# Order of the PE instructions inside one pipelined attention and frequency-mix step: max and side transposes, query and projection products

A Trainium2 kernel in raw Bass, reviewed for correctness before it was run.

## The reference

~~~python
import numpy as np
import jax
import jax.numpy as jnp
def _softmax(x, axis=-1):
    return jax.nn.softmax(x, axis=axis)
def _gelu(x):
    return jax.nn.gelu(x, approximate=True)
def _silu(x):
    return jax.nn.silu(x)
def _sigmoid(x):
    return jax.nn.sigmoid(x)
def _layernorm(x, axis=-1, eps=1e-05):
    m = jnp.mean(x, axis=axis, keepdims=True)
    v = jnp.var(x, axis=axis, keepdims=True)
    return (x - m) / jnp.sqrt(v + eps)
def _scatter_add(tgt, idx, src, axis=0):
    return tgt.at[idx].add(src)
def _segment_sum(src, seg, n):
    return jax.ops.segment_sum(src, seg, n)
kernel_name = 'mk_audio_tower_d1_tok_aud1d1024_r4_da87fd'
def setup_inputs(seed: int=0):
    np.random.seed(seed)
    _w = jnp.asarray
    def _rec_inputs():
        import jax
        import jax.numpy as jnp
        _rk = jax.random.key(seed)
        x = -9.80646e-05 + 1.00041 * jax.random.normal(jax.random.fold_in(_rk, 1), (32, 1024), jnp.float32)
        return x
    x = _rec_inputs()
    def _L0_tok_setup():
        import jax, jax.numpy as jnp
        import numpy as np
        P = 16
        key = jax.random.key(seed)
        ks = jax.random.split(key, 7)
        B, L = (128, 1024)
        I, H = (512, 256)
        F = 2 * P
        s_in = 1.0 / np.sqrt(F)
        s_mid = 1.0 / np.sqrt(I)
        return {'x': jax.random.normal(ks[0], (B, L), jnp.float32), 'W_h': jax.random.normal(ks[1], (I, F), jnp.float32) * s_in, 'b_h': jax.random.normal(ks[2], (I,), jnp.float32) * s_in, 'W_o': jax.random.normal(ks[3], (H, I), jnp.float32) * s_mid, 'b_o': jax.random.normal(ks[4], (H,), jnp.float32) * s_mid, 'W_r': jax.random.normal(ks[5], (H, F), jnp.float32) * s_in, 'b_r': jax.random.normal(ks[6], (H,), jnp.float32) * s_in}
    _L0_tok_all = _L0_tok_setup()
    _L0_tok_in = {k: v for k, v in _L0_tok_all.items() if k in ('W_h', 'b_h', 'W_o', 'b_o', 'W_r', 'b_r')}
    del _L0_tok_all
    def _L0_attn_setup():
        import jax, jax.numpy as jnp
        import numpy as np
        import math
        B, S, E, H = (2, 512, 256, 16)
        D = E // H
        key = jax.random.key(seed)
        ks = jax.random.split(key, 5)
        scale_p = 1.0 / math.sqrt(D)
        return {'x': jax.random.normal(ks[0], (B, S, E), dtype=jnp.float32), 'Wq': jax.random.normal(ks[1], (D, D), dtype=jnp.float32) * scale_p, 'Wk': jax.random.normal(ks[2], (D, D), dtype=jnp.float32) * scale_p, 'Wv': jax.random.normal(ks[3], (D, D), dtype=jnp.float32) * scale_p, 'W_out': jax.random.normal(ks[4], (E, E), dtype=jnp.float32) * (1.0 / math.sqrt(E)), 'b_out': jnp.zeros((E,), dtype=jnp.float32)}
    _L0_attn_all = _L0_attn_setup()
    _L0_attn_in = {k: v for k, v in _L0_attn_all.items() if k in ('Wq', 'Wk', 'Wv', 'W_out', 'b_out')}
    del _L0_attn_all
    def _L0_ffn_setup():
        import jax, jax.numpy as jnp
        import numpy as np
        B, N, D = (4, 512, 256)
        SPARSITY = 0.01
        key = jax.random.key(seed)
        k1, k2, k3 = jax.random.split(key, 3)
        x = jax.random.normal(k1, (B, N, D), dtype=jnp.float32)
        spatial = jax.random.normal(k2, (D, D), dtype=jnp.float32) * 0.02
        freq = jnp.fft.fft(spatial, axis=-1)
        k = int(D * SPARSITY)
        mag = jnp.abs(freq)
        kth = jax.lax.top_k(mag, k)[0][:, -1:]
        w_sparse = jnp.where(mag >= kth, freq, 0.0 + 0j)
        bias = jax.random.normal(k3, (D,), dtype=jnp.float32) * 0.01
        return {'x': x, 'w_freq_real': jnp.real(w_sparse).astype(jnp.float32), 'w_freq_imag': jnp.imag(w_sparse).astype(jnp.float32), 'bias': bias}
    _L0_ffn_all = _L0_ffn_setup()
    _L0_ffn_in = {k: v for k, v in _L0_ffn_all.items() if k in ('w_freq_real', 'w_freq_imag', 'bias')}
    del _L0_ffn_all
    return {'x': x, 'L0_tok_W_h': _L0_tok_in['W_h'], 'L0_tok_b_h': _L0_tok_in['b_h'], 'L0_tok_W_o': _L0_tok_in['W_o'], 'L0_tok_b_o': _L0_tok_in['b_o'], 'L0_tok_W_r': _L0_tok_in['W_r'], 'L0_tok_b_r': _L0_tok_in['b_r'], 'L0_attn_Wq': _L0_attn_in['Wq'], 'L0_attn_Wk': _L0_attn_in['Wk'], 'L0_attn_Wv': _L0_attn_in['Wv'], 'L0_attn_W_out': _L0_attn_in['W_out'], 'L0_attn_b_out': _L0_attn_in['b_out'], 'L0_ffn_w_freq_real': _L0_ffn_in['w_freq_real'], 'L0_ffn_w_freq_imag': _L0_ffn_in['w_freq_imag'], 'L0_ffn_bias': _L0_ffn_in['bias']}
def reference(x, L0_tok_W_h, L0_tok_b_h, L0_tok_W_o, L0_tok_b_o, L0_tok_W_r, L0_tok_b_r, L0_attn_Wq, L0_attn_Wk, L0_attn_Wv, L0_attn_W_out, L0_attn_b_out, L0_ffn_w_freq_real, L0_ffn_w_freq_imag, L0_ffn_bias):
    import jax
    import jax.numpy as jnp
    def _L0_tok_ref(x, W_h, b_h, W_o, b_o, W_r, b_r):
        import jax, jax.numpy as jnp
        import numpy as np
        P = 16
        B, L = x.shape
        pad = -L % P
        mask = jnp.ones_like(x)
        if pad > 0:
            x = jnp.pad(x, ((0, 0), (pad, 0)))
            mask = jnp.pad(mask, ((0, 0), (pad, 0)))
        xp = x.reshape(B, -1, P)
        mp = mask.reshape(B, -1, P)
        x_cat = jnp.concatenate([xp, mp], axis=-1)
        hid = jax.nn.silu(jnp.einsum('bnf,if->bni', x_cat, W_h) + b_h)
        out = jnp.einsum('bni,hi->bnh', hid, W_o) + b_o
        res = jnp.einsum('bnf,hf->bnh', x_cat, W_r) + b_r
        return out + res
    def _L0_attn_ref(x, Wq, Wk, Wv, W_out, b_out):
        import jax, jax.numpy as jnp
        import numpy as np
        import math
        B, S, E, H = (2, 512, 256, 16)
        D = E // H
        b, s, e = x.shape
        xh = x.reshape(b, s, H, D)
        q = jnp.einsum('bshd,ed->bshe', xh, Wq)
        k = jnp.einsum('bshd,ed->bshe', xh, Wk)
        v = jnp.einsum('bshd,ed->bshe', xh, Wv)
        energy = jnp.einsum('bqhd,bkhd->bhqk', q, k) / jnp.sqrt(jnp.float32(e))
        attn = jax.nn.softmax(energy, axis=-1)
        out = jnp.einsum('bhqk,bkhd->bqhd', attn, v).reshape(b, s, e)
        return out @ W_out.T + b_out
    def _L0_ffn_ref(x, w_freq_real, w_freq_imag, bias):
        import jax, jax.numpy as jnp
        import numpy as np
        B, N, D = (4, 512, 256)
        SPARSITY = 0.01
        w = jax.lax.complex(w_freq_real, w_freq_imag)
        x_freq = jnp.fft.fft(x, axis=-1)
        y_freq = jnp.einsum('bnd,do->bno', x_freq, w)
        y = jnp.real(jnp.fft.ifft(y_freq, axis=-1))
        return y + bias
    h = _L0_tok_ref(x, L0_tok_W_h, L0_tok_b_h, L0_tok_W_o, L0_tok_b_o, L0_tok_W_r, L0_tok_b_r)
    h = h + _L0_attn_ref(_layernorm(h, axis=-1), L0_attn_Wq, L0_attn_Wk, L0_attn_Wv, L0_attn_W_out, L0_attn_b_out)
    h = h + _L0_ffn_ref(_layernorm(h, axis=-1), L0_ffn_w_freq_real, L0_ffn_w_freq_imag, L0_ffn_bias)
    return h
_drawn_inputs = setup_inputs
def setup_inputs(seed=0):
    import zlib
    import numpy as np
    out = dict(_drawn_inputs(seed))
    spreads = {'L0_attn_b_out': (0.0, 0.1)}
    factors = {'L0_ffn_bias': 8.0}
    for name, (base, spread) in spreads.items():
        noise = np.random.default_rng([zlib.crc32(name.encode()), seed]).standard_normal(out[name].shape)
        drawn = base * np.exp(spread * noise) if base else spread * noise
        out[name] = jnp.asarray(drawn.astype(out[name].dtype))
    for name, factor in factors.items():
        out[name] = (out[name] * factor).astype(out[name].dtype)
    return out
~~~

## The kernel before

This version passed the check below.

Parts that the change does not touch are left out, as marked.

~~~python
from contextlib import ExitStack
import concourse.bass as bass
import numpy as np
from concourse import mybir
F32 = mybir.dt.float32
BF16 = mybir.dt.bfloat16
F32R = mybir.dt.float32r
ALU = mybir.AluOpType
ACT = mybir.ActivationFunctionType
AX_X = mybir.AxisListType.X
P = 128
BATCH, LENGTH = 32, 1024
PATCH = 16
TOK = LENGTH // PATCH
TERMS = 6
TERM = PATCH + 1
STACK = TERMS * TERM
HID = 512
NC = HID // P
D = 256
HEADS, HD = 16, 16
T = BATCH * TOK // P
GROUP = 4
HALF = D // P
HEAD = 4
QUADS = 4
AWAKE_FIRST, AWAKE_NEXT = 8, 1
WHOLE_ON = 14
WHOLE_SIDE = 14
EPS = 1e-5
def launch_constants():
# ... lines 32 to 38 left out
    parity = (np.stack([r // HD % 2, r // HD % 2, r // TOK, r // TOK, r % 4 // 2, r % 4 // 2], 1)
              == [0, 1, 0, 1, 0, 1]).astype(np.float32)
# ... lines 41 to 51 left out
FOLDED = np.concatenate([np.arange(P), [P], np.arange(D - 1, P, -1)])
def audio_tower_kernel(nc, a, out):
    with ExitStack() as ctx:
        def sb(name, shape, dtype=F32):
            return ctx.enter_context(nc.sbuf_tensor(name, shape, dtype))
        def sem(name):
            return ctx.enter_context(nc.semaphore(name))
# ... lines 59 to 146 left out
        bank = [ctx.enter_context(nc.psum_tensor(f"bank{i}", [P, 512], F32)) for i in range(8)]
        bank16 = [b[:].bitcast(BF16) for b in bank]
        HID_BANK, MIX_BANK = (0, 1), (6, 5)
        WO_BANK = (2, 3)
        WR_BANK = 7
        VALUE_BANK, HALFWAY_BANK, MIXW_BANK = 2, 3, 7
        X_BANK, PV_BANK, MAX_BANK, PROJ_BANK = 4, 5, 6, 7
        FREQ_BANK, SIDE_BANK, QUERY_BANK = PROJ_BANK, MAX_BANK, X_BANK
        LAST_SUMS_BANK, LAST_PROJ_BANK, LAST_FREQ_BANK = X_BANK, X_BANK, 0
# ... lines 156 to 217 left out
        X_SLOTS = (slice(0, 3), slice(3, 5), slice(5, 6))
        W_SLOTS = (slice(1, 6, 2), slice(2, 5, 2), slice(0, 1))
# ... lines 220 to 388 left out
        def _(pool):
# ... lines 390 to 531 left out
            EARLY = T // 2 + 2
# ... lines 533 to 810 left out
        def _(pe):
# ... lines 812 to 854 left out
                                 start=(t >= 2), stop=(t == 0))
                if t == 0:
                    last.then_inc(mix_done, 1)
            def mix(t, par):
                pe.wait_ge(h_copied, t - 1)
                skipped(t, par)
                pe.wait_ge(hi_done, t + 1)
                leading(t, par, wo_hi, range(NC))
                leading(t, par, wo_lo, range(NC))
                pe.wait_ge(lo_done, t + 1)
                remaining(t, par)
            pe.wait_ge(w_copied, 1)
            pe.wait_ge(x_copied, 1)
            hidden(0, 0)
            pe.wait_ge(ident_loaded, 16)
            pe.wait_ge(wo_loaded, 16)
            turn_wo(0)
            hidden(1, 1)
            turn_wo(1)
            pe.wait_ge(hi_done, 1)
            pe.wait_ge(x_copied, 2)
            pe.wait_ge(wo_led, 1)
            leading(0, 0, wo_hi, (0, 1))
            pe.wait_ge(wo_copied, 1)
            leading(0, 0, wo_hi, (2, 3))
            pe.wait_ge(lo_done, 1)
            remaining(0, 0)
            pe.wait_ge(wr_placed, 3)
            for c in range(HALF):
                last = pe.transpose(bank16[WR_BANK][:, c * P:(c + 1) * P], w_terms[:, NC + c, :], ident16[:])
            last.then_inc(wr_turned, 1)
            hidden(2, 0)
            pe.wait_ge(hi_done, 2)
            leading(1, 1, wo_hi, range(NC))
            pe.wait_ge(wo_split, 2)
            leading(0, 0, wo_lo, range(NC))
            pe.wait_ge(wr_copied, 1)
            skipped(0, 0)
            leading(1, 1, wo_lo, range(NC))
            skipped(1, 1)
            pe.wait_ge(lo_done, 2)
            remaining(1, 1)
            def small_products():
                pe.wait_ge(reps_set, 2)
                pe.matmul(bank[4][:, 0:P], wrep[:, 0, :], wrep[:, 1, :], start=True, stop=True).then_inc(small_done, 1)
                pe.matmul(bank[4][:, P:2 * P], erep[:], wrep[:, 2, :], start=True, stop=True).then_inc(small_done, 1)
            def turn_wout():
                pe.wait_ge(wout_loaded, 16)
                for c in range(HALF):
                    for k in range(HALF):
                        last = pe.transpose(bank[2 + c][:, k * P:(k + 1) * P], wout_raw[:, k, c * P:(c + 1) * P], ident[:])
                    last.then_inc(wout_turned, 1)
            def scores_inputs(t):
                pe.wait_ge(xzT_copied, 2 * (t + 1))
                pe.wait_ge(q_copied, t + 1)
            def scores(t):
                for half in range(HALF):
                    for b in range(2):
                        for j in range(QUADS):
                            rows32 = slice(32 * j, 32 * j + 32)
                            last = pe.matmul(bank[j][TOK * b:TOK * b + TOK, half * P:(half + 1) * P],
                                             qT[t % 3][rows32, half, TOK * b:TOK * b + TOK],
                                             xzT[t % 3][rows32, 2 * half + b, :, :].rearrange("p e k -> p (e k)"),
                                             start=True, stop=True)
                            if half == HALF - 1 and b == 1:
                                last.then_inc(scores_done, 1)
            def keyed_scores(t):
                for half in range(HALF):
                    for b in range(2):
                        for j in range(QUADS):
                            rows32 = slice(32 * j, 32 * j + 32)
                            at0 = D + half * P + TOK * b
                            for e in range(2):
                                pe.matmul(bank[j][TOK * e:TOK * e + TOK, at0:at0 + TOK],
                                          xzT[t % 3][rows32, 2 * half + b, e, :],
                                          qT[t % 3][rows32, half, TOK * b:TOK * b + TOK],
                                          start=(half == 0 and b == 0), stop=False, skip_group_check=True)
            def take_max(t):
                pe.wait_ge(max_copied, HALF * (t + 1))
                if t == 0:
                    pe.wait_ge(minus_set, 1)
                for j in range(QUADS):
                    rows32 = slice(32 * j, 32 * j + 32)
                    pe.matmul(bank[j][:, D:2 * D], minus_rows[rows32, :],
                              maxT[rows32, :, :].rearrange("p h q -> p (h q)"),
                              start=False, stop=True, skip_group_check=True).then_inc(keyed_done, 1)
            def turn_max(t):
                pe.wait_ge(max_lo_set, t + 1)
                if t == 0:
                    pe.wait_ge(h_copied, T - 1)
                pe.transpose(bank[MAX_BANK][:, 0:P], max_terms[:].rearrange("p j r -> p (j r)").bitcast(F32),
                             ident[:]).then_inc(max_turned, 1)
            def turn_side(t):
                pe.wait_ge(h2_done, t + 1)
                if t == T - 1:
                    pe.wait_ge(side_copied, t)
                for half in range(HALF):
                    last = pe.transpose(bank[SIDE_BANK][:, D + half * P:D + (half + 1) * P],
                                        h2[t % 2][:, half * P:(half + 1) * P], ident[:])
                last.then_inc(side_turned, 1)
            def weigh(t):
                pe.wait_ge(exp_done, QUADS * (t + 1))
                pe.wait_ge(xblk_same, t + 1)
                pe.wait_ge(xblk_crossed[t % 2], 32 * (t // 2 + 1))
                if t == 0:
                    pe.wait_ge(h_copied, T)
                sums = bank[LAST_SUMS_BANK if t == T - 1 else PV_BANK]
                for j in range(QUADS):
                    last = pe.matmul(sums[32 * j:32 * j + 32, D:2 * D], pair_ones[:], pT[:, j, :], start=True, stop=True)
                if t == T - 1:
                    last.then_inc(last_sums_done, 1)
                for half in range(HALF):
                    for b in range(2):
                        cols = slice(half * P + TOK * b, half * P + TOK * (b + 1))
                        for j in range(QUADS):
                            last = pe.matmul(bank[PV_BANK][32 * j:32 * j + 32, cols],
                                             xblk[t % 2][:, b, half * P + 32 * j:half * P + 32 * j + 32],
                                             pT[:, j, cols], start=True, stop=True)
                last.then_inc(pv_done, 1)
            def mix_freq(t):
                pe.wait_ge(side_copied, t + 1)
                if t == 0:
                    pe.wait_ge(mix_split, 1)
                if t >= 1:
                    pe.wait_ge(y_set, t)
                for half in range(HALF):
                    for w in (mix_hi, mix_lo):
                        pe.matmul(bank[FREQ_BANK][:, D:2 * D], side_hi[:, half * P:(half + 1) * P], w[:, half, :],
                                  start=(half == 0 and w is mix_hi), stop=False)
                pe.wait_ge(side_lo_set, t + 1)
                for half in range(HALF):
                    last = pe.matmul(bank[FREQ_BANK][:, D:2 * D], side_lo[:, half * P:(half + 1) * P], mix_hi[:, half, :],
                                     start=False, stop=(half == HALF - 1))
                last.then_inc(freq_done, 1)
            def mix_freq_whole(t, half):
                pe.wait_ge(side_copied, t + 1)
                if t == T - 2:
                    pe.wait_ge(y_set, t)
                out_f = bank[LAST_FREQ_BANK][:, 0:D] if t == T - 1 else bank[FREQ_BANK][:, D:2 * D]
                turned = last_sideT if t == T - 1 else sideT
                last = pe.matmul(out_f, turned[:, half * P:(half + 1) * P], mix_whole[:, half, :],
                                 start=(half == 0), stop=(half == HALF - 1))
                if half == HALF - 1:
                    last.then_inc(freq_done, 1)
            def project(t):
                if t == 0:
                    pe.wait_ge(mix_kept, 1)
                if t >= WHOLE_ON:
                    pe.wait_ge(on_set, t + 1)
                    for half in range(HALF):
                        last = pe.matmul(bank[LAST_PROJ_BANK if t == T - 1 else PROJ_BANK][:, 0:D], onT[:, half, :],
                                         value_whole[:, half, :],
                                         start=(half == 0), stop=(half == HALF - 1))
                    last.then_inc(proj_done, 1)
                    return
                pe.wait_ge(on_hi_set, t + 1)
                for half in range(HALF):
                    for w in (value_hi, value_lo):
                        pe.matmul(bank[PROJ_BANK][:, 0:D], on_hi[:, half, :], w[:, half, :],
                                  start=(half == 0 and w is value_hi), stop=False)
                pe.wait_ge(on_lo_set, t + 1)
                for half in range(HALF):
                    last = pe.matmul(bank[PROJ_BANK][:, 0:D], on_lo[:, half, :], value_hi[:, half, :],
                                     start=False, stop=(half == HALF - 1))
                last.then_inc(proj_done, 1)
            def turn_x(t):
                pe.wait_ge(xh_set, t + 1)
                if t >= 1:
                    pe.wait_ge(q_copied, t)
                    pe.wait_ge(xzT_copied, 2 * t)
                for half in range(HALF):
                    last = pe.transpose(bank[X_BANK][:, half * P:(half + 1) * P], xh[t % 2][:, half * P:(half + 1) * P],
                                        ident[:])
                last.then_inc(x1_turned, 1)
            def query(t):
                pe.wait_ge(x_lo_set, t + 1)
                if t == 0:
                    pe.wait_ge(score_split, 1)
                out_q = bank[QUERY_BANK][:, D:2 * D]
                pe.matmul(out_q, score_hi[:], x_hi[:], start=True, stop=False)
                pe.matmul(out_q, score_lo[:], x_hi[:], start=False, stop=False)
                pe.matmul(out_q, score_hi[:], x_lo[:], start=False, stop=True).then_inc(q_done, 1)
            def value_weights():
                pe.wait_ge(small_copied, 2)
                for c in range(HALF):
                    pe.matmul(bank[VALUE_BANK][:, c * D:(c + 1) * D], wv_blocks[:], woutT[:, c, :],
                              start=True, stop=True).then_inc(value_done, 1)
            def rows_spectrum(c):
                pe.wait_ge(cols_set, 4)
                half = bank[HALFWAY_BANK][:, c * D:(c + 1) * D]
                pe.matmul(half, cols[:, 2 * c, :], cosine[:], start=True, stop=False)
                pe.matmul(half, cols[:, 2 * c + 1, :], sine[:], start=False, stop=True).then_inc(halfway_done, 1)
            def cols_spectrum(c):
                pe.wait_ge(halfway_copied, 2)
                half = bank[MIXW_BANK][:, c * D:(c + 1) * D]
                pe.matmul(half, halfway[:, 0, c * P:(c + 1) * P], cosine[:], start=True, stop=False)
                pe.matmul(half, halfway[:, 1, c * P:(c + 1) * P], sine[:], start=False, stop=True).then_inc(mixw_done, 1)
            def step(i):
                if i == 1:
                    turn_x(4)
                if i >= 1:
                    turn_side(i - 1)
                if 0 <= i + 1 < T:
                    turn_max(i + 1)
                if 0 <= i < T - 3 and i != 1:
                    turn_x(i + 3)
                if 0 <= i + 2 < T:
                    scores_inputs(i + 2)
                    scores(i + 2)
                if 0 <= i + 1 < T:
                    keyed_scores(i + 1)
                    take_max(i + 1)
                if 1 <= i < T - 2:
                    mix_freq(i - 1)
                if i >= 0:
                    project(i)
                if 0 <= i + 3 < T:
                    query(i + 3)
                if i == -1:
                    cols_spectrum(1)
                if 0 <= i + 1 < T:
                    weigh(i + 1)
            for t in range(2, T):
                if t == 3:
                    pe.wait_ge(x_late_copied, 1)
                    turn_stacks(2 * HEAD, 2 * HEAD, 7, x_late_turned)
                    small_products()
                if t == 4:
                    turn_wout()
                if t == 7:
                    pe.wait_ge(x_late_copied, 2)
                if t + 1 < T:
                    hidden(t + 1, (t + 1) % 2)
                if t == 2:
                    pe.wait_ge(x_late_placed, 3)
                    turn_stacks(HEAD, HEAD, 7, x_late_turned)
                if t == T // 2:
                    turn_x(0)
                if t == T // 2 + 2:
                    query(0)
                if t == T // 2 + 3:
                    turn_x(1)
                if t == T - 3:
                    query(1)
                if t == T - 2:
                    turn_x(2)
                if t == T - 1:
                    pe.wait_ge(lo_done, T)
                    pe.wait_ge(value_kept, 1)
                    pe.wait_ge(halfway_copied, 2)
                    scores_inputs(0)
                    scores(0)
                mix(t, t % 2)
                if t == 5:
                    pe.wait_ge(wout_copied, HALF)
                    value_weights()
                if t == 7:
                    for c in range(2):
                        rows_spectrum(c)
            cols_spectrum(0)
            for i in range(-1, T - 1):
                step(i)
            turn_side(T - 2)
            mix_freq(T - 3)
            project(T - 1)
            mix_freq_whole(T - 2, 0)
            turn_side(T - 1)
            mix_freq_whole(T - 2, 1)
            for half in range(HALF):
                mix_freq_whole(T - 1, half)
_INS = {
    "x": "x", "L0_tok_W_h": "W_h", "L0_tok_b_h": "b_h", "L0_tok_W_o": "W_o", "L0_tok_b_o": "b_o",
    "L0_tok_W_r": "W_r", "L0_tok_b_r": "b_r", "L0_attn_Wq": "Wq", "L0_attn_Wk": "Wk", "L0_attn_Wv": "Wv",
    "L0_attn_W_out": "W_out", "L0_attn_b_out": "b_out", "L0_ffn_w_freq_real": "wr", "L0_ffn_w_freq_imag": "wi",
    "L0_ffn_bias": "bias",
}
def kernel(**inputs):
    import concourse.bacc as _bacc
    from concourse.bass_utils import run_bass_kernel_spmd as _run
    nc = _bacc.Bacc("TRN2", target_bir_lowering=False, num_devices=1)
    arrays, args = {}, {}
    data = {short: np.asarray(inputs[name]) for name, short in _INS.items()}
    for short in ("wr", "wi"):
        data[short] = data[short][FOLDED][:, FOLDED]
    data.update(launch_constants())
    for short, v in data.items():
        v = np.ascontiguousarray(v)
        arrays[f"in_{short}"] = v
        args[short] = nc.dram_tensor(f"in_{short}", v.shape, mybir.dt.from_np(v.dtype), kind="ExternalInput").ap()
    out = nc.dram_tensor("out_0", (BATCH, TOK, D), F32, kind="ExternalOutput").ap()
    audio_tower_kernel(nc, args, out)
    r = _run(nc, [arrays], core_ids=[0])
    return r.results[0]["out_0"]
~~~

## The change

The steady-state `step(i)` on the PE is re-ordered so that work feeding the next tile is issued sooner. The transpose of the row maxima for tile i+1 goes ahead of the side transpose for tile i-1, so that the maxima reach `take_max` and the exponentials earlier. The query product for tile i+3 goes ahead of the projection of tile i, so that the PE need not wait for the normalised attention output first. All semaphores, banks and buffers stay as they were.

~~~diff
--- before.py
+++ after.py
@@ -1051,12 +1051,12 @@
                 pe.matmul(half, halfway[:, 1, c * P:(c + 1) * P], sine[:], start=False, stop=True).then_inc(mixw_done, 1)
             def step(i):
                 if i == 1:
                     turn_x(4)
+                if 0 <= i + 1 < T:
+                    turn_max(i + 1)
                 if i >= 1:
                     turn_side(i - 1)
-                if 0 <= i + 1 < T:
-                    turn_max(i + 1)
                 if 0 <= i < T - 3 and i != 1:
                     turn_x(i + 3)
                 if 0 <= i + 2 < T:
                     scores_inputs(i + 2)
@@ -1065,12 +1065,12 @@
                     keyed_scores(i + 1)
                     take_max(i + 1)
                 if 1 <= i < T - 2:
                     mix_freq(i - 1)
+                if 0 <= i + 3 < T:
+                    query(i + 3)
                 if i >= 0:
                     project(i)
-                if 0 <= i + 3 < T:
-                    query(i + 3)
                 if i == -1:
                     cols_spectrum(1)
                 if 0 <= i + 1 < T:
                     weigh(i + 1)
~~~

## The check

The check is the build for the chip, then a run in the instruction-level simulator with its race detector on. The run must end, and the outputs must be finite and agree with the reference within bounds. The ways it can end:

A. it passes
B. a data race: two accesses to the same memory (SBUF, PSUM or DRAM) that nothing orders, a PSUM bank conflict among them
C. a semaphore race: a wait that different increments can meet, or an increment or clear that is not ordered with a wait and can change what the wait sees
D. deadlock or hang: instructions wait on each other for ever, whether the build finds the cycle, the simulator stops, or the run times out
E. NaN or inf turns up in an output or on the way
F. wrong values: finite, but they differ from the reference by more than the check allows
G. a read of memory that was never written or still holds another tile's data, or an access out of bounds
H. the build refuses the kernel: no space, an operand or instruction that the hardware rules do not allow, or a check of the builder such as low-precision accumulation
I. the chip stops the program with an error

## The review, before the run

Only the PE's order changes, so increment totals are the same. Two things can break: a cross-engine wait cycle, or an ordering that the old PE order supplied silently.

**Same-address hazards, found safe**
- `turn_max(i+1)` overwrites `bank[6][:, 0:P]`. The previous reader is covered by `pe.wait_ge(max_copied, HALF * (t + 1))` in `take_max(i)`, one step earlier.
- `turn_side(i-1)` overwrites `bank[6][:, D:2*D]`. The copy of side i-2 was awaited by `pe.wait_ge(side_copied, t + 1)` in `mix_freq(i-2)`, up to step 13. `turn_side(13)` in step 14 follows `mix_freq(12)`.
- `project(i)` overwrites `bank[7][:, 0:D]`. `turn_side(i-1)` still comes earlier in the step and waits `h2_done` >= i.
- `query(i+3)` overwrites `bank[4][:, D:2*D]`. `turn_x(i+3)` has already waited `q_copied` >= i+3; in step 1 the early `turn_x(4)` does so.
- `qT[t % 3]`: the last reader of slot i is `keyed_scores(i)` in step i-1, before either query position.
- `weigh(i+1)` still follows `project(i)`, whose `on_hi_set`/`on_lo_set` or `on_set` wait protects bank 5.
- Step -1 has no `turn_side` or `project`, so its order is unchanged. Step 0 has no `turn_side`.
- The arithmetic is unchanged, and the sums keep their order.

**Bank 6, the place that deserves least trust**

`SIDE_BANK` and `MAX_BANK` are both bank 6. The PSUM page of the Trainium skill says that two engines on one bank and quadrant collide even at disjoint columns. The author evidently respects this. `LAST_SUMS_BANK` puts the last sums in bank 4 so they can be read while PV is written to bank 5. `LAST_PROJ_BANK` does the same for the last projection, although `turn_side(T-2)` already covers its address hazard.

In the old order, `turn_side(i-1)` and then `turn_max(i+1)` were issued back to back. A reader that waits for `max_turned` >= i+2 therefore knew that both writes to bank 6 were finished.

In the new order, `max_turned` reaches i+2 before `turn_side(i-1)` writes columns 256 to 511. With i = 1, `turn_max(2)` raises `max_turned` to 3. The max copy may then read columns 0 to 127 while `turn_side(0)` writes the same bank on all 128 partitions.

The PE's only wait there is `pe.wait_ge(h2_done, t + 1)`. That cannot stand for "max copied". In the old program `h2_done` = i had to come before `turn_max(i+1)`, so it never depends on that copy. The wait on `max_copied` comes only later, in `take_max(i+1)`.

The step is safe only if the omitted reader also has, before its max copy, a wait that covers `turn_side(i-1)`, such as `side_turned` >= i or a later PE increment. The max copy gates the exponentials, so it is likely to go first with `max_turned` as its only wait.

**Wait cycles**
- `turn_max(i+1)` now needs `max_lo_set` >= i+2 before `side_turned` reaches i. If the engine making `max_lo` copies side i-1 first, the PE and that engine wait on each other at i = 1. The maxima come from `scores(i+1)` in step i-1, so they are probably produced before the side copy, but the visible code does not prove it.
- `query(i+3)` now needs `x_lo_set` >= i+4 before `proj_done` reaches i+1. If the `x_lo` producer first handles `h2(i)`, this hangs at i = 0. Its data come from `turn_x(i+3)`, earlier in the step, so independence is plausible but also unproved.

**Query against the bank 4 reads**

`query(i+3)` writes bank 4 after `x_lo_set`. The prologue queries rely on that wait in the same way, so it probably covers the reads of the transposed x. The earlier position adds only a small risk.

Chances: A 0.26, B 0.46, C 0.02, D 0.21, E 0.01, F 0.02, G 0.01, H 0.005, I 0.005.

Forecast: B

## The result

The version failed with a data race.

~~~text
PsumBankConflict: PSUM bank conflict (core 0): Activation READ(bank6) and the earlier PE WRITE(bank6) both use PSUM bank 6, partitions 0-31, and nothing orders them: the earlier instruction is PE instruction #520 and engine Activation is only synchronized with PE instructions through #518. Two engines may not access one 2048-byte PSUM bank within the same 32-partition quadrant at the same time, reads included and whether or not their bytes overlap (here partitions 0-127 on PE and 0-127 on Activation): the bank is one single-ported RAM per partition and the hardware does not arbitrate. On trn2 the NEFF runs to completion and NRT reports TRAINIUM_NC_ERROR_TYPE_PSUM_COLLISION (NRT_EXEC_COMPLETED_WITH_ERR, code 1004), a colliding read can return corrupted data and a colliding Activation or DVE write is mostly dropped; measured for every pairing of a PE write, an Activation read or write and a DVE read or write in one block, clean across quadrants and across banks. Order the two with a semaphore wait, or put them on different banks. (neuron-cc's scheduler fences such pairs, in a pass concourse does not run; Tile serializes the accesses to each PSUM bank.)
Prior Instruction I-2619 :  PE Matmult out=[dt.float32@bank6_set+384:[[512, 128], [1, 128]]] in=[dt.float32@ident_set:[[128, 128], [1, 128]], dt.float32@h2_0_set+128:[[256, 128], [1, 128]]] start_tensor_calc=True stop_tensor_calc=True is_transpose=True tile_size=(128, 128) tile_position=(0, 0)  update:S[side_turned]++1
Current Instruction I-335 : ACT Activation wait:S[max_turned]>=3 out=[dt.float32r@maxT_set:[[256, 128], [1, 128]]] in=[dt.float32@bank6_set:[[512, 128], [1, 128]], 0, dt.float32@parity_sb_set+4:[[6, 128], [1, 1]], 0] func=ActivationFunctionType.Copy  update:S[max_copied]++1
~~~

## The repair

A later version passed the same check. Against the failing version:

~~~diff
--- before.py
+++ after.py
@@ -1046,22 +1046,22 @@
                 pe.matmul(half, cols[:, 2 * c + 1, :], sine[:], start=False, stop=True).then_inc(halfway_done, 1)
             def cols_spectrum(c):
                 pe.wait_ge(halfway_copied, 2)
                 half = bank[MIXW_BANK][:, c * D:(c + 1) * D]
                 pe.matmul(half, halfway[:, 0, c * P:(c + 1) * P], cosine[:], start=True, stop=False)
                 pe.matmul(half, halfway[:, 1, c * P:(c + 1) * P], sine[:], start=False, stop=True).then_inc(mixw_done, 1)
             def step(i):
                 if i == 1:
                     turn_x(4)
+                if i >= 1:
+                    turn_side(i - 1)
                 if 0 <= i + 1 < T:
                     turn_max(i + 1)
-                if i >= 1:
-                    turn_side(i - 1)
                 if 0 <= i < T - 3 and i != 1:
                     turn_x(i + 3)
                 if 0 <= i + 2 < T:
                     scores_inputs(i + 2)
                     scores(i + 2)
                 if 0 <= i + 1 < T:
                     keyed_scores(i + 1)
                     take_max(i + 1)
                 if 1 <= i < T - 2:
~~~

## Why

**The lines.** The change moved `turn_max(i + 1)` in front of `turn_side(i - 1)` inside `step(i)`. Both functions write PSUM bank 6, because `FREQ_BANK, SIDE_BANK, QUERY_BANK = PROJ_BANK, MAX_BANK, X_BANK` makes `SIDE_BANK` the same bank as `MAX_BANK`, which is 6. `turn_max` fills columns 0 to 127, and `turn_side` fills columns 256 to 511. The columns are disjoint, but the bank and the quadrants are shared.

**The trip.**
- `turn_max` adds one to `max_turned` per tile: tile 0 in `step(-1)`, tile 1 in `step(0)`, tile 2 in `step(1)`. The message's `wait:S[max_turned]>=3` is therefore met by `turn_max(2)` in `step(1)`.
- `step(1)` is also the first step that runs `turn_side`, with t = 0. The prior instruction reads `h2_0_set+128` and writes `bank6_set+384`. That is t % 2 = 0 and half = 1, and it carries the `side_turned` increment.

**The order of events in the failing version.**
1. The PE issues the transpose of `turn_max(2)`, which raises `max_turned` to 3.
2. The PE passes `pe.wait_ge(h2_done, t + 1)` and issues the two transposes of `turn_side(0)`.
3. The Activation engine is released by `max_turned` >= 3 and reads 128 columns of bank 6 into `maxT`, adding to `max_copied`.

Nothing orders steps 2 and 3. The message says that Activation is synchronized with PE only through #518, while the conflicting write is #520. This fits #518 as the `turn_max(2)` transpose and #519 and #520 as the two side transposes. That numbering is inferred from the code order. The PE does wait for the max copy, but only later, in `take_max(2)`.

**Why the old order was clean.** The two side transposes were issued before `turn_max(2)`. The skill's tensor engine page says that matmuls start and complete in program order. A reader released by `max_turned` >= 3 therefore came after both writes.

**The repair.** It puts `if i >= 1: turn_side(i - 1)` back in front of `turn_max(i + 1)`. That is the whole repair. It cures the fault: the increment Activation already waits for again implies that the side writes are done. No check is relaxed.

**What has nothing to do with it.** The other half of the change, `query(i + 3)` before `project(i)`, is still present in the version that passed. It is neither the cause nor a hang or a race by itself.

**What is not settled.**
- The failing run got past the `max_lo_set` wait of `turn_max(2)` and issued `turn_side(0)`, so the wait cycle suspected at i = 1 did not occur. The run stopped at the conflict, so it does not show the later steps of that order.
- The repaired order lets `turn_max(i + 1)` follow `turn_side(i - 1)` directly, so the reader of the side columns must be kept off bank 6 by a wait in the lines left out. The passing run indicates that such an order exists, but not which line gives it.
- A repair that keeps `turn_max` first, with a `max_copied` wait before the side transposes, is not run.

## On a chip

Yes, when the Activation read and the side transposes overlap in time. The skill's PSUM page records that a TensorE write and a ScalarE read on one bank and quadrant raise `PSUM_COLLISION` even at disjoint columns, and that colliding reads mostly return wrong data; here that could corrupt the maxima in `maxT`. How often the two would overlap depends on when `h2_done` arrives, and no chip run of this kernel is shown.

## The review in hindsight

The review was right, and its letter was the one that came. The deciding step was "In the new order, `max_turned` reaches i+2 before `turn_side(i-1)` writes columns 256 to 511", worked out as i = 1 with `max_turned` at 3 and `turn_side(0)` as the writer. The message shows exactly that pair.

It also closed the one visible escape. It argued that the `h2_done` wait cannot imply that the max copy is finished, because in the passing program `h2_done` came before `turn_max(i+1)`.

Two limits remain. It checked bank 6 in one direction only: a reader of the side columns against the `turn_max` write that followed it in the old order was not discussed, although bank aliasing makes that pair equally sensitive. The suspected hang from moving `query(i+3)` is ruled out by the repaired version, which keeps that move and passes. The suspected hang through `max_lo_set` at i = 1 did not come either: the message shows the PE past `turn_max(2)` and through the write of `turn_side(0)`.

## What to carry to other kernels

When two producers on the PE are re-ordered, list the PSUM bank of each output, following aliases such as `SIDE_BANK` and `MAX_BANK` to their number. For each reader of that bank, ask which PE writes its semaphore wait covers. A wait covers only the PE instructions up to the one that increments, so a write moved behind that increment loses that order against the reader and needs another one. Disjoint columns do not help: the message puts the conflict at bank and quadrant.
